# A change to a kernel

A Trainium2 kernel in Tile for eight cores. Each change is traced through the code before it is run; then its result is given, and at the end why.

## The inputs

From the reference program:

~~~python
kernel_name = 'mk_conv_seq_d2_conv_nchw64_80d3bd'
~~~

The reference program's inputs, by name, type and shape, before any split over the cores:

~~~text
x: bfloat16 [16, 64, 128, 128]
L0_conv_w1: bfloat16 [64, 64, 20, 20]
L1_conv_w1: bfloat16 [64, 64, 3, 3]
L1_conv_w2: bfloat16 [64, 64, 3, 3]
L1_conv_bn0_g: bfloat16 [64]
L1_conv_bn0_b: bfloat16 [64]
L1_conv_bn0_m: bfloat16 [64]
L1_conv_bn0_v: bfloat16 [64]
L1_conv_bn1_g: bfloat16 [64]
L1_conv_bn1_b: bfloat16 [64]
L1_conv_bn1_m: bfloat16 [64]
L1_conv_bn1_v: bfloat16 [64]
L1_conv_bn2_g: bfloat16 [64]
L1_conv_bn2_b: bfloat16 [64]
L1_conv_bn2_m: bfloat16 [64]
L1_conv_bn2_v: bfloat16 [64]
L1_conv_prelu1_a: bfloat16 [64]
L1_conv_prelu2_a: bfloat16 [64]
~~~

## The kernel

This version passes the check below. Lines that stand in the diff are not repeated here, as marked.

~~~python
from contextlib import ExitStack
import ml_dtypes
import numpy as np
from concourse import mybir
from concourse.bass import AP, Dst, RemoteDMATransfer
from concourse.libnrt import (
    PhysicalAddress,
    get_dma_mask_from_physical,
    logical_to_physical_core_id,
)
N = 128
K1 = 20
def _gauss_matrix(n):
    t = np.arange(-4, 5, dtype=np.float64)
    k = np.exp(-0.5 * t * t)
    k /= k.sum()
    g = np.zeros((n, n))
    for o in range(n):
        for i in range(9):
            g[o, min(max(o + i - 4, 0), n - 1)] += k[i]
    return g
def _tables():
    n = np.arange(N)
# ... lines 24 to 30 stand in the diff
        psi = b + 2 * np.pi * (k1 + k)[None, :] / N
# ... lines 32 to 44 stand in the diff
    c, s = np.cos(ang) @ g.T, np.sin(ang) @ g.T
    phi = (np.einsum('ab,cd->acbd', c[:K1], c[:K1]) - np.einsum('ab,cd->acbd', s[:K1], s[:K1])
           - np.einsum('ab,cd->acbd', s[1:], c[1:]) - np.einsum('ab,cd->acbd', c[1:], s[1:]))
    phi = phi.reshape(K1 * K1, N, N) / (N * N)
    return t1, r, phi, _gauss_matrix(16), _gauss_matrix(64)
G8 = [list(range(8))]
BF = mybir.dt.bfloat16
F32 = mybir.dt.float32
# ... lines 53 to 59 stand in the diff
    "L1_conv_bn1_g", "L1_conv_bn1_b", "L1_conv_bn1_m", "L1_conv_bn1_v",
    "L1_conv_bn2_g", "L1_conv_bn2_b", "L1_conv_bn2_m", "L1_conv_bn2_v",
    "L1_conv_prelu1_a", "L1_conv_prelu2_a",
]
def input_shard_spec():
    return {"x": (("core_a", "core_b", "hbm"), None, None, None)}
def _peer(arm, r):
    lg = arm.logical - arm.logical % 8 + r
    ph = logical_to_physical_core_id(lg, arm.node_id_4)
    pa = PhysicalAddress.from_phys(ph, node_id=arm.node_id_4)
    return pa, get_dma_mask_from_physical(int(arm) % 128, ph)
def _peer_mask_to(arm, r):
    lg = arm.logical - arm.logical % 8 + r
    return get_dma_mask_from_physical(logical_to_physical_core_id(lg, arm.node_id_4), int(arm) % 128)
def _a2a_masks(arm):
    reach = [_peer(arm, r)[1] for r in range(8)]
    free = list(range(16))
    out = [0] * 8
    for r in sorted(range(8), key=lambda r: bin(reach[r]).count("1")):
        pick = [e for e in free if reach[r] >> e & 1][:2]
        out[r] = sum(1 << e for e in pick)
        free = [e for e in free if e not in pick]
    return out
def kernel(tc, ins, outs):
    nc = tc.nc
    out = outs[0]
    x, w1 = ins["x"], ins["L0_conv_w1"]
# ... lines 87 to 118 stand in the diff
        wl = [keep.tile([128, 3, 2, 2, 64], BF, name=f"wl{i}") for i in range(2)]
        wc = [keep.tile([64, 64, 3, 3], BF, name=f"wc{i}") for i in range(2)]
        wr = [keep.tile([64, 3, 3, 64], BF, name=f"wr{i}") for i in range(2)]
        sc = keep.tile([128, 20], F32, name="sc")
# ... lines 123 to 170 stand in the diff
        nc.vector.tensor_mul(q3, s3, P3[:, :, 2])
        nc.vector.tensor_sub(t3, P3[:, :, 1], q3)
        s0, s1, s2 = (sc[:, i : i + 1] for i in range(3))
        t0, tb1, tb2 = (sc[:, i : i + 1] for i in range(3, 6))
        a1, a2 = P[:, 12:13], P[:, 13:14]
        gg = sc[:, 10:12]
        nc.vector.tensor_scalar(gg, P[:, 12:14], 1.0, None, ALU.is_le)
        nc.vector.tensor_scalar(gg, gg, 2.0, -1.0, ALU.mult, ALU.add)
        g1, g2 = sc[:, 10:11], sc[:, 11:12]
        s1g, t1g, s2g, t2g, xs, xo = (sc[:, i : i + 1] for i in range(12, 18))
        nc.vector.tensor_mul(s1g, s1, g1)
        nc.vector.tensor_mul(t1g, tb1, g1)
        nc.vector.tensor_mul(s2g, s2, g2)
        nc.vector.tensor_mul(t2g, tb2, g2)
# ... lines 185 to 408 stand in the diff
                            cc.wait_inc(credit, 2, block_collective=True)
# ... lines 410 to 417 stand in the diff
~~~

## The check

Each version is built for the chip and then run in the instruction-level simulator with its race detector on. The run must end, and the outputs must be finite and agree with the reference within bounds. A version can fail by a data race, a semaphore race, a deadlock, NaN or inf, wrong values, a read of memory that it has not written, or a refusal by the build. The simulator fills memory that was never written with NaN and refuses most reads of bytes that still belong to an earlier tile. Tile gives a tile its slot at its first write; tiles of one tag take their slots in the order in which the code first writes them, while other ready work may be reordered; a deadlock over slots is found when the kernel is built.

## Change 1, to the kernel above

~~~diff
--- before.py
+++ after.py
@@ -24,7 +24,9 @@
     k = np.arange(K1)
     a = 2 * np.pi * np.outer(n, k) / N
     t1 = np.concatenate([np.cos(a), np.sin(a)], 1)
-    r = np.zeros((N, K1, 2, 3, K1))
+    t1 = t1.reshape(64, 2, 40)
+    t1 = np.concatenate([t1, t1], 0)
+    r = np.zeros((N, K1, 2, 2, K1))
     b = 2 * np.pi * np.outer(n, k) / N
     neg = (-k) % K1
     for k1 in range(K1):
@@ -32,13 +34,11 @@
         R = [np.cos(b) - np.sin(psi), -np.sin(b) - np.cos(psi)]
         for cs in range(2):
             p, q = 0.5 * R[cs], 0.5 * R[cs][:, neg]
-            if k1 in (0, 10):
-                r[:, k1, cs, 1] = p + q
-                r[:, k1, cs, 2] = p - q
-            else:
-                r[:, k1, cs, 0] = p
-                r[:, k1, cs, 1] = q
-                r[:, k1, cs, 2] = -q
+            if k1 <= 10:
+                r[:, k1, cs] += p[:, None]
+            if k1 in (0, 10) or k1 > 10:
+                r[:, k1, cs, 0] += q
+                r[:, k1, cs, 1] -= q
     g = _gauss_matrix(N)
     kk = np.arange(K1 + 1)
     ang = 2 * np.pi * np.outer(kk, n) / N
@@ -53,7 +53,17 @@
 ET = mybir.EngineType
 ACTF = mybir.ActivationFunctionType
 ALU = mybir.AluOpType
-BASE = [(5 * j) >> 1 for j in range(8)]
+ST, UN = 26, 29
+def _modes():
+    cols = []
+    for j in range(8):
+        for u in range(ST if j < 7 else UN):
+            k = ST * j + u
+            a, b = divmod(k, K1)
+            na, nb = (-a) % K1, (-b) % K1
+            cols.append(k)
+            cols.append(-1 if na * K1 + nb == k or a == 0 else na * K1 + nb)
+    return cols + [-1, -1]
 NS = 3
 VECS = [
     "L1_conv_bn0_g", "L1_conv_bn0_b", "L1_conv_bn0_m", "L1_conv_bn0_v",
@@ -87,32 +97,37 @@
     def const(name, a):
         return nc.inline_tensor(np.ascontiguousarray(a, dtype=np.float32).astype(ml_dtypes.bfloat16), name=name)
     t1_np, r_np, phi_np, gb, gc = _tables()
-    cols = list(range(33)) + list(range(96, 128))
-    basis_np = phi_np[:, :, cols].reshape(4, 100, N, 65).transpose(1, 2, 0, 3)
+    basis_np = np.zeros((424, N, 66))
+    for i, m in enumerate(_modes()):
+        if m >= 0:
+            basis_np[i, :, 0:33] = phi_np[m][:, 0:33]
+            basis_np[i, :, 34:66] = phi_np[m][:, 96:128]
+    basis_np = basis_np.reshape(4, 106, N, 66).transpose(1, 2, 0, 3)
     bd_np = np.zeros((128, 128))
     bd_np[:64, :64] = gc.T
     bd_np[64:, 64:] = gc.T
-    gsel_np = np.zeros((128, 2, 4, 8))
+    gsel_np = np.zeros((4, 8, 2, 2, 2, 4, 2, 8))
     for q in range(4):
-        for b in range(16):
-            for par in range(2):
-                gsel_np[32 * q + b, par, q] = gb[par::2, b]
-    c_t1 = const("c_t1", t1_np)
-    c_rt = const("c_rt", r_np.reshape(128, 2400))
+        for s in range(2):
+            for b in range(16):
+                for par in range(2):
+                    gsel_np[q, b // 2, s, b % 2, par, q, s] = gb[par::2, b]
+    c_t1 = const("c_t1", t1_np.reshape(128, 80))
+    c_rt = const("c_rt", r_np.reshape(128, 1600))
     c_basis = const("c_basis", basis_np)
-    c_misc = const("c_misc", np.concatenate([np.eye(128), bd_np, gsel_np.reshape(128, 64)], 1))
+    c_misc = const("c_misc", np.concatenate([np.eye(128), bd_np, gsel_np.reshape(128, 128)], 1))
     es = ExitStack()
     with es:
         keep = es.enter_context(tc.sbuf_pool(name="keep", bufs=1))
         psum = es.enter_context(tc.psum_pool(name="psum", bufs=1))
         def pa_(tag="pa", bufs=4):
             return psum.tile([128, 512], F32, name="p_" + tag, tag=tag, bufs=bufs)
-        basis = keep.tile([100, N, 4, 65], BF, name="basis")
-        stg = [keep.tile([128, 8, 128], BF, name=f"stg{i}") for i in range(6)]
-        misc = keep.tile([128, 320], BF, name="misc")
+        basis = keep.tile([106, N, 4, 66], BF, name="basis")
+        stg = [keep.tile([128, 4 if i < 2 else 8, 128], BF, name=f"stg{i}") for i in range(7)]
+        misc = keep.tile([128, 384], BF, name="misc")
         ident, bdg = misc[:, 0:128], misc[:, 128:256]
-        gsel = misc[:, 256:320].rearrange("p (a n) -> p a n", a=2)
-        t1 = keep.tile([128, 40], BF, name="t1")
+        gsel = misc[:, 256:384].rearrange("p (a n) -> p a n", a=2)
+        t1 = keep.tile([128, 2, 40], BF, name="t1")
         V = keep.tile([14, 64], BF, name="V")
         V2 = keep.tile([14, 128], BF, name="V2")
         P = keep.tile([128, 14], F32, name="P")
@@ -123,48 +138,76 @@
         xc = keep.tile([128, 66], BF, name="xc")
         hc = keep.tile([128, 65], BF, name="hc")
         c2 = keep.tile([128, 64], BF, name="c2")
-        zt = keep.tile([100, 512], BF, name="zt")
+        zt = keep.tile([106, 512], BF, name="zt")
         tmps = [keep.tile([128, 4, 2, 35], F32, name=f"tmp{i}") for i in range(2)]
+        man = tc.manual_schedule()
+        man.__enter__()
         l0cm = tc.sbuf_pool(name="l0", bufs=1)
         l0 = l0cm.__enter__()
-        xt = l0.tile([128, 128, 128], BF, name="xt")
-        S1 = l0.tile([128, 128, 40], BF, name="S1")
-        rt = l0.tile([128, 20, 2, 60], BF, name="rt")
-        Wt = l0.tile([128, 64, 3, 20], BF, name="Wt")
-        Wn = l0.tile([128, 64, 3, 20], BF, name="Wn")
-        Xs = l0.tile([128, 8, 2, 60], BF, name="Xs")
-        X1 = l0.tile([128, 8, 2, 60], BF, name="X1")
-        Yb = l0.tile([128, 15, 64], BF, name="Yb")
-        Zs = l0.tile([128, 8, 60], BF, name="Zs")
-        Z2 = l0.tile([128, 400], BF, name="Z2")
-        zz = l0.tile([128, 512], BF, name="zz")
-        nc.scalar.dma_start(out=t1[:], in_=c_t1[:])
+        xt = l0.tile([128, 64, 2, 128], BF, name="xt")
+        S1 = l0.tile([128, 40, 128], BF, name="S1")
+        rt = l0.tile([128, 20, 2, 40], BF, name="rt")
+        Wt = l0.tile([128, 64, 49], BF, name="Wt")
+        Xs = l0.tile([128, 8, 2, 2, UN], BF, name="Xs")
+        X1 = l0.tile([128, 8, 2, 2, UN], BF, name="X1")
+        Yb = l0.tile([128, 8, 64], BF, name="Yb")
+        Zs = l0.tile([128, 8, 64], BF, name="Zs")
+        Z2 = l0.tile([128, 424], BF, name="Z2")
+        nc.scalar.dma_start(out=t1[:].rearrange("p a b -> p (a b)"), in_=c_t1[:])
         nc.scalar.dma_start(out=misc[:], in_=c_misc[:])
         for i, wname in enumerate(["L1_conv_w1", "L1_conv_w2"]):
             nc.scalar.dma_start(out=wc[i][:].rearrange("o i a b -> o (i a b)"), in_=ins[wname].rearrange("o i a b -> o (i a b)"))
         for i, v in enumerate(VECS):
-            nc.gpsimd.dma_start(out=V[i : i + 1, :], in_=ins[v].rearrange("(a c) -> a c", a=1))
-        xv = x.rearrange("b c h w -> h (b c) w")
-        for k in range(8):
-            nc.sync.dma_start(out=xt[:, 16 * k : 16 * k + 16, :], in_=xv[:, 16 * k : 16 * k + 16, :])
-        nc.sync.dma_start(out=rt[:].rearrange("p a b c -> p (a b c)"), in_=c_rt[:])
+            eng = nc.gpsimd if i < 9 else nc.scalar
+            eng.dma_start(out=V[i : i + 1, :], in_=ins[v].rearrange("(a c) -> a c", a=1))
+        xv = x.rearrange("b c (h p) w -> b h c (p w)", p=2)
+        chunks = [(b, 16 * k, 16) for k in range(3) for b in range(2)] + [(0, 48, 16), (1, 48, 8), (1, 56, 8)]
+        for n, (b, c0, cn) in enumerate(chunks):
+            nc.sync.dma_start(out=xt[64 * b : 64 * b + 64, c0 : c0 + cn].rearrange("p c a w -> p c (a w)"), in_=xv[b, :, c0 : c0 + cn, :])
+            if n == 5:
+                nc.sync.dma_start(out=rt[:].rearrange("p a b c -> p (a b c)"), in_=c_rt[:])
+        w1f = w1.rearrange("i o a b -> i o (a b)")
         for arm in tc.SwitchCoreId([ET.SP], 128):
-            b0 = BASE[arm.logical % 8]
-            wf = w1.rearrange("i o a b -> i o (a b)")
-            nc.sync.dma_start(out=Wt[0:64].rearrange("p o a b -> p o (a b)"), in_=wf[:, :, b0 * 20 : b0 * 20 + 60])
-            for t in range(3):
-                r = (20 - b0 - t) % 20
-                nc.sync.dma_start(out=Wn[64:128, :, t, :], in_=w1[:, :, r, :])
+            k0 = ST * (arm.logical % 8)
+            ex = [k - k0 for k in range(20, 220, 20) if 0 <= k - k0 < UN]
+            lo = min([20] + [28 - u for u in ex])
+            nc.sync.dma_start(out=Wt[0:64, :, 0:UN], in_=w1f[:, :, k0 : k0 + UN])
+            if k0 == 0:
+                nc.sync.dma_start(out=Wt[64:128, :, 28:48], in_=w1f[:, :, 0:20])
+                nc.sync.dma_start(out=Wt[64:128, :, 8:28], in_=w1f[:, :, 380:400])
+            else:
+                nc.sync.dma_start(out=Wt[64:128, :, lo:49], in_=w1f[:, :, 372 - k0 + lo : 421 - k0])
         for k in range(16):
             nc.sync.dma_start(out=basis[:, 8 * k : 8 * k + 8], in_=c_basis[:, 8 * k : 8 * k + 8])
+        s1n = [0]
+        def stage1(n):
+            b, c0, cn = chunks[n]
+            for h in range(0, cn, 8):
+                ps = pa_("pa")
+                for j in range(8):
+                    for p in range(2):
+                        nc.tensor.matmul(ps[:, 40 * j : 40 * j + 40], lhsT=xt[64 * b : 64 * b + 64, c0 + h + j, p, :], rhs=t1[64 * b : 64 * b + 64, p, :], start=p == 0, stop=p == 1)
+                bc = 64 * b + c0 + h
+                dst = S1[:, :, bc : bc + 8].rearrange("p k n -> p n k")
+                src = ps[:, 0:320].rearrange("p (n k) -> p n k", n=8)
+                (nc.scalar.copy if s1n[0] % 2 else nc.vector.tensor_copy)(dst, src)
+                s1n[0] += 1
+        eps = sc[:, 9:10]
+        nc.vector.memset(eps, 1e-5)
+        nc.vector.memset(Z2[:, 422:424], 0.0)
+        nc.vector.memset(xc[:], 0.0)
+        for i in range(2):
+            nc.gpsimd.memset(wl[i][:], 0.0)
+            nc.gpsimd.tensor_copy(wr[i][:], wc[i][:].rearrange("o i a b -> o b a i"))
+        for n in range(4):
+            stage1(n)
         pv = pa_("pb")
         nc.vector.tensor_copy(V2[:, 0:64], V[:])
         nc.vector.tensor_copy(V2[:, 64:128], V[:])
         nc.tensor.matmul(pv[:, 0:14], lhsT=V2[:], rhs=ident[0:14, 0:14], start=True, stop=True)
         nc.vector.tensor_copy(P[:], pv[:, 0:14])
         P3 = P[:, 0:12].rearrange("p (k f) -> p k f", k=3)
-        s3, t3, q3, eps = sc[:, 0:3], sc[:, 3:6], sc[:, 6:9], sc[:, 9:10]
-        nc.vector.memset(eps, 1e-5)
+        s3, t3, q3 = sc[:, 0:3], sc[:, 3:6], sc[:, 6:9]
         nc.scalar.activation(q3, P3[:, :, 3], ACTF.Sqrt, bias=eps)
         nc.vector.reciprocal(q3, q3)
         nc.vector.tensor_mul(s3, q3, P3[:, :, 0])
@@ -185,224 +228,242 @@
         nc.vector.tensor_mul(xs, s0, g2)
         nc.vector.tensor_mul(xo, s0, tb2)
         nc.vector.tensor_sub(xo, t0, xo)
+        nc.vector.tensor_scalar(xc[:, 1:65], xc[:, 1:65], t0, None, ALU.add)
         for i in range(2):
-            nc.gpsimd.memset(wl[i][:], 0.0)
-            nc.gpsimd.tensor_copy(wr[i][:], wc[i][:].rearrange("o i a b -> o b a i"))
-            wcv = wr[i][:]
+            pA, pB = pa_("pb"), pa_("pb")
+            idn = ident[0:64, 0:64]
             for kx in range(3):
-                pw = pa_("pb")
-                idn = ident[0:64, 0:64]
-                nc.tensor.matmul(pw[:, 0:64], lhsT=wcv[:, kx, 0:2, :].rearrange("p a i -> p (a i)"), rhs=idn, start=True, stop=True)
-                nc.tensor.matmul(pw[:, 64:128], lhsT=wcv[:, kx, 1:3, :].rearrange("p a i -> p (a i)"), rhs=idn, start=True, stop=True)
-                nc.tensor.matmul(pw[0:64, 128:192], lhsT=wcv[:, kx, 2, :], rhs=idn, start=True, stop=True)
-                nc.tensor.matmul(pw[64:128, 128:192], lhsT=wcv[:, kx, 0, :], rhs=idn, start=True, stop=True)
-                for dst, src, h in (
-                    (wl[i][:, kx, 0, 0, :], pw[:, 0:64], slice(0, 128)),
-                    (wl[i][:, kx, 1, 1, :], pw[:, 64:128], slice(0, 128)),
-                    (wl[i][0:64, kx, 1, 0, :], pw[0:64, 128:192], slice(0, 64)),
-                    (wl[i][64:128, kx, 0, 1, :], pw[64:128, 128:192], slice(64, 128)),
-                ):
-                    if i:
-                        nc.vector.tensor_scalar(dst, src, g1[h], None, ALU.mult)
-                    else:
-                        nc.vector.tensor_copy(dst, src)
-        nc.vector.memset(xc[:], 0.0)
-        nc.vector.tensor_scalar(xc[:, 1:65], xc[:, 1:65], t0, None, ALU.add)
+                wk = wr[i][:, kx]
+                c = slice(64 * kx, 64 * kx + 64)
+                d = slice(192 + 64 * kx, 256 + 64 * kx)
+                nc.tensor.matmul(pA[:, c], lhsT=wk[:, 0:2, :].rearrange("p a i -> p (a i)"), rhs=idn, start=True, stop=True)
+                nc.tensor.matmul(pA[:, d], lhsT=wk[:, 1:3, :].rearrange("p a i -> p (a i)"), rhs=idn, start=True, stop=True)
+                nc.tensor.matmul(pB[0:64, c], lhsT=wk[:, 2, :], rhs=idn, start=True, stop=True)
+                nc.tensor.matmul(pB[64:128, c], lhsT=wk[:, 0, :], rhs=idn, start=True, stop=True)
+            f, lo, hi = slice(0, 128), slice(0, 64), slice(64, 128)
+            for dst, src, h in (
+                (wl[i][:, :, 0, 0, :], pA[:, 0:192], f),
+                (wl[i][:, :, 1, 1, :], pA[:, 192:384], f),
+                (wl[i][lo, :, 1, 0, :], pB[lo, 0:192], lo),
+                (wl[i][hi, :, 0, 1, :], pB[hi, 0:192], hi),
+            ):
+                src = src.rearrange("p (k o) -> p k o", k=3)
+                if i:
+                    nc.vector.tensor_scalar(dst, src, g1[h], None, ALU.mult)
+                else:
+                    nc.vector.tensor_copy(dst, src)
+        def conv(ps, i, src):
+            for kx in range(3):
+                for sl in range(2):
+                    nc.tensor.matmul(ps, lhsT=wl[i][:, kx, sl].rearrange("p a o -> p (a o)"), rhs=src(kx, sl), start=kx + sl == 0, stop=kx + sl == 3)
+        stage1(4)
+        stage1(5)
         pc = pa_("pb")
-        for kx in range(3):
-            for sl in range(2):
-                nc.tensor.matmul(pc[:, 0:65], lhsT=wl[0][:, kx, sl].rearrange("p a o -> p (a o)"), rhs=xc[:, sl : sl + 65], start=kx + sl == 0, stop=kx + sl == 3)
+        conv(pc[:, 0:65], 0, lambda kx, sl: xc[:, sl : sl + 65])
         nc.scalar.activation(hc[:], pc[:, 0:65], ACTF.Identity, bias=t1g, scale=s1g)
         nc.vector.scalar_tensor_tensor(hc[:], hc[:], a1, hc[:], ALU.mult, ALU.max)
         nc.vector.memset(hc[0:64, 0:1], 0.0)
         nc.vector.memset(hc[64:128, 64:65], 0.0)
+        stage1(6)
         pc = pa_("pb")
-        for kx in range(3):
-            for sl in range(2):
-                nc.tensor.matmul(pc[:, 0:64], lhsT=wl[1][:, kx, sl].rearrange("p a o -> p (a o)"), rhs=hc[:, sl : sl + 64], start=kx + sl == 0, stop=kx + sl == 3)
+        conv(pc[:, 0:64], 1, lambda kx, sl: hc[:, sl : sl + 64])
         nc.scalar.activation(c2[:], pc[:, 0:64], ACTF.Identity, bias=t2g, scale=s2g)
         nc.vector.scalar_tensor_tensor(c2[:], c2[:], a2, c2[:], ALU.mult, ALU.max)
         nc.vector.tensor_scalar(c2[:], c2[:], g2, None, ALU.mult)
-        for i in range(6):
-            ts = 0 if i == 0 else 60 if i == 5 else 8
+        def prefill(i, eng):
+            n = 2 if i < 2 else 4
+            ts = 0 if i == 0 else 60 if i == 6 else 8
             for b in range(2):
                 for par in range(2):
-                    eng = nc.vector if (b + par) % 2 else nc.gpsimd
                     dst = stg[i][64 * b : 64 * b + 64].rearrange("p (t a) w -> p t a w", a=2)[:, :, par, 35:93]
-                    src = c2[64 * par : 64 * par + 64, ts : ts + 4].unsqueeze(2).to_broadcast([64, 4, 58])
+                    src = c2[64 * par : 64 * par + 64, ts : ts + n].unsqueeze(2).to_broadcast([64, n, 58])
                     eng.tensor_copy(dst, src)
-        for k in range(16):
-            ps = pa_("pa")
-            for j in range(8):
-                nc.tensor.matmul(ps[:, 40 * j : 40 * j + 40], lhsT=xt[:, 8 * k + j, :], rhs=t1[:], start=True, stop=True)
-            dst = S1[:, 8 * k : 8 * k + 8, :].rearrange("p a b -> p (a b)")
-            if k % 2:
-                nc.scalar.copy(dst, ps[:, 0:320])
-            else:
-                nc.vector.tensor_copy(dst, ps[:, 0:320])
-        pX = [pa_("pb"), pa_("pb")]
-        ops = []
-        for k1 in range(20):
-            kn = (20 - k1) % 20
+        for i in range(5):
+            prefill(i, nc.gpsimd)
+        stage1(7)
+        stage1(8)
+        pX = pa_("pb")
+        for n, k1 in enumerate(range(20)):
             for cs in range(2):
-                lhsT = S1[:, :, cs * 20 + k1]
-                if k1 not in (0, 10):
-                    ops.append((k1, lhsT, rt[:, k1, cs, 0:20].unsqueeze(1).to_broadcast([128, 2, 20])))
-                ops.append((kn, lhsT, rt[:, k1, cs, 20:60]))
-        seen = set()
-        last = {r // 10: n for n, (r, _, _) in enumerate(ops)}
-        for n, (r, lhsT, rhs) in enumerate(ops):
-            h = r // 10
-            nc.tensor.matmul(pX[h][:, 40 * (r % 10) : 40 * (r % 10) + 40], lhsT=lhsT, rhs=rhs, start=h not in seen, stop=last[h] == n, skip_group_check=True)
-            seen.add(h)
+                r = min(k1, 20 - k1)
+                dst = pX[:, 0:440].rearrange("p (e k) -> p e k", e=2)[:, :, 20 * r : 20 * r + 20]
+                nc.tensor.matmul(dst, lhsT=S1[:, 20 * cs + k1, :], rhs=rt[:, k1, cs, :], start=n + cs == 0, stop=n + cs == 20, skip_group_check=True)
         for h in range(2):
-            v = pX[h][:, 0:400].rearrange("p (g t e k) -> p g t e k", g=2, t=5, e=2)
-            for b in range(2):
-                for e in range(2):
-                    for o in range(2):
-                        dst = Xs[64 * e : 64 * e + 64, 4 * h + o : 4 * h + o + 3 : 2, b, :].rearrange("p g (t k) -> p g t k", t=3)
-                        src = v[64 * b : 64 * b + 64, :, 2 * o : 2 * o + 3, e, :]
-                        if e:
-                            nc.scalar.copy(dst, src)
-                        else:
-                            nc.vector.tensor_copy(dst, src)
-        for t in range(3):
-            nc.gpsimd.tensor_copy(Wt[64:128, :, t, 0:1], Wn[64:128, :, t, 0:1])
-            nc.gpsimd.tensor_copy(Wt[64:128, :, t, 1:20], Wn[64:128, :, t, 19:0:-1])
-        nc.vector.memset(zz[:], 0.0)
+            for s in range(2):
+                for b in range(2):
+                    dst = Xs[64 * h : 64 * h + 64, :, s, b, :]
+                    v = pX[64 * b : 64 * b + 64, 220 * (h ^ s) : 220 * (h ^ s) + 211]
+                    src = AP(v.tensor, v.offset, [v.ap[0], [ST, 8], [1, UN]])
+                    sg = -1.0 if (h, s) == (0, 1) else 1.0
+                    if b:
+                        nc.scalar.mul(dst, src, sg)
+                    else:
+                        nc.vector.tensor_scalar(dst, src, sg, None, ALU.mult)
         with tc.collective(replica_groups=G8, shared_outs=[X1[:]], sems=1) as cc:
             for arm in tc.SwitchCoreId([ET.Pool], 128):
                 me, ms = arm.logical % 8, _a2a_masks(arm)
                 tr = []
                 for r in range(8):
                     pa, _ = _peer(arm, r)
-                    src = Xs[:, r].rearrange("p b m -> p (b m)")
-                    tr.append(RemoteDMATransfer(dma_engine_mask=ms[r], src=src, dst=Dst(X1[:, me].rearrange("p b m -> p (b m)"), rid=pa.rid, pnc=pa.pnc, write_sem=cc.sems[0].sem)))
+                    src = Xs[:, r].rearrange("p s b m -> p (s b m)")
+                    tr.append(RemoteDMATransfer(dma_engine_mask=ms[r], src=src, dst=Dst(X1[:, me].rearrange("p s b m -> p (s b m)"), rid=pa.rid, pnc=pa.pnc, write_sem=cc.sems[0].sem)))
                 cc.remote_dma_fused(tr)
             cc.wait_inc(cc.sems[0], 16, acquire=[X1[:]])
+        for arm in tc.SwitchCoreId([ET.DVE], 128):
+            k0 = ST * (arm.logical % 8)
+            for u in range(UN):
+                if (k0 + u) % 20 == 0:
+                    nc.vector.tensor_copy(Wt[64:128, :, 48 - u : 49 - u], Wt[64:128, :, 28 - u : 29 - u])
+        prefill(5, nc.gpsimd)
+        prefill(6, nc.gpsimd)
         pY = [pa_("pa"), pa_("pa")]
-        for h in range(2):
-            nc.tensor.matmul(pY[h][:], lhsT=zz[:, 0:128], rhs=zz[:], start=True, stop=False, skip_group_check=True)
-        X1v = X1[:].rearrange("p r b m -> p (r b) m")
-        for m in range(60):
-            g, q, t, k = m // 4, m % 4, m // 20, m % 20
-            nc.tensor.matmul(pY[g // 8][32 * q : 32 * q + 16, 64 * (g % 8) : 64 * (g % 8) + 64], lhsT=X1v[:, :, m], rhs=Wt[:, :, t, k], start=False, stop=True, skip_group_check=True)
+        X1v = X1[:].rearrange("p r s b m -> p (r s b) m")
+        for u in range(UN):
+            g, q = u // 4, u % 4
+            for h in range(2):
+                nc.tensor.matmul(pY[h][32 * q : 32 * q + 32, 64 * g : 64 * g + 64], lhsT=X1v[64 * h : 64 * h + 64, :, u], rhs=Wt[64 * h : 64 * h + 64, :, 48 - u if h else u], start=True, stop=True)
+        Ya = l0.tile([128, 512], F32, name="Ya")
         Yf = Yb[:].rearrange("p g o -> p (g o)")
-        nc.vector.tensor_copy(Yf[:, 0:512], pY[0][:])
-        nc.scalar.copy(Yf[:, 512:960], pY[1][:, 0:448])
+        for p, lo, hi in ((128, 0, 256), (128, 256, 448), (32, 448, 512)):
+            nc.scalar.copy(Ya[0:p, lo:hi], pY[1][0:p, lo:hi])
+            nc.vector.tensor_add(Yf[0:p, lo:hi], Ya[0:p, lo:hi], pY[0][0:p, lo:hi])
         pZ = pa_("pb")
-        for g in range(15):
+        for g in range(8):
+            k, n = (128, 64) if g < 7 else (32, 16)
             for par in range(2):
-                nc.tensor.matmul(pZ[64 * par : 64 * par + 64, 32 * g : 32 * g + 32], lhsT=Yb[:, g, :], rhs=gsel[:, par, :], start=True, stop=True)
+                nc.tensor.matmul(pZ[64 * par : 64 * par + 64, 64 * g : 64 * g + n], lhsT=Yb[0:k, g, :], rhs=gsel[0:k, par, 0:n], start=True, stop=True)
         zsv = Zs[:].rearrange("p r m -> p m r")
-        pzv = pZ[:, 0:480].rearrange("p (m r) -> p m r", r=8)
-        nc.vector.tensor_copy(zsv[:, 0:30], pzv[:, 0:30])
-        nc.scalar.copy(zsv[:, 30:60], pzv[:, 30:60])
-        with tc.collective(replica_groups=G8, shared_outs=[Z2[:]], sems=1) as cc:
+        pzv = pZ[:, 0:464].rearrange("p (m r) -> p m r", r=8)
+        nc.vector.tensor_copy(zsv[:, 0:26], pzv[:, 0:26])
+        nc.scalar.copy(zsv[:, 26:58], pzv[:, 26:58])
+        with tc.collective(replica_groups=G8, shared_outs=[Z2[:, 0:422]], sems=1) as cc:
             for arm in tc.SwitchCoreId([ET.Pool], 128):
                 me, ms = arm.logical % 8, _a2a_masks(arm)
-                f = 20 * (me % 2)
+                n = 58 if me == 7 else 52
                 tr = []
                 for r in range(8):
                     pa, _ = _peer(arm, r)
-                    dst = Z2[:, BASE[me] * 20 + f : BASE[me] * 20 + 60]
-                    tr.append(RemoteDMATransfer(dma_engine_mask=ms[r], src=Zs[:, r, f:60], dst=Dst(dst, rid=pa.rid, pnc=pa.pnc, write_sem=cc.sems[0].sem)))
+                    dst = Z2[:, 52 * me : 52 * me + n]
+                    tr.append(RemoteDMATransfer(dma_engine_mask=ms[r], src=Zs[:, r, 0:n], dst=Dst(dst, rid=pa.rid, pnc=pa.pnc, write_sem=cc.sems[0].sem)))
                 cc.remote_dma_fused(tr)
-            cc.wait_inc(cc.sems[0], 16, acquire=[Z2[:]])
+            cc.wait_inc(cc.sems[0], 16, acquire=[Z2[:, 0:422]])
         pT = pa_("pb")
         for m in range(4):
-            nc.tensor.matmul(pT[0:100, 128 * m : 128 * m + 128], lhsT=Z2[:, 100 * m : 100 * m + 100], rhs=bdg, start=True, stop=True)
-        nc.vector.tensor_copy(zt[:, 0:256], pT[0:100, 0:256])
-        nc.scalar.copy(zt[:, 256:512], pT[0:100, 256:512])
+            nc.tensor.matmul(pT[0:106, 128 * m : 128 * m + 128], lhsT=Z2[:, 106 * m : 106 * m + 106], rhs=bdg, start=True, stop=True)
+        nc.vector.tensor_copy(zt[:, 0:256], pT[0:106, 0:256])
+        nc.scalar.copy(zt[:, 256:512], pT[0:106, 256:512])
         l0cm.__exit__(None, None, None)
         img = es.enter_context(tc.sbuf_pool(name="img", bufs=1, reuse_waits="tile"))
-        slots = [img.tile([128, 7, 1024], BF, name=f"slot{i}") for i in range(NS)]
         xr = [img.tile([128, 64, 74], BF, name=f"xr{i}") for i in range(2)]
         xb = [img.tile([128, 66, 2, 38], BF, name=f"xb{i}") for i in range(2)]
         hb = [img.tile([128, 65, 74], BF, name=f"hb{i}") for i in range(2)]
+        slots = [img.tile([128, 7, 1024], BF, name=f"slot{i}") for i in range(NS)]
         for b in range(2):
-            nc.gpsimd.memset(xr[b][:, :, 33:40], 0.0)
+            xb2 = xb[b][:].rearrange("p v k w -> p v (k w)")
+            nc.gpsimd.memset(xr[b][:, :, 33:39], 0.0)
             nc.gpsimd.memset(xr[b][:, :, 72:74], 0.0)
-            nc.vector.tensor_scalar(xr[b][:, :, 33:40], xr[b][:, :, 33:40], t2g, None, ALU.add)
-            nc.vector.memset(xb[b][:, 0:66:65], 0.0)
-            nc.vector.memset(xb[b][:, 1:65, 0, 0:1], 0.0)
-            nc.vector.memset(xb[b][:, 1:65, 1, 37:38], 0.0)
-            nc.vector.memset(xb[b][:, 1:65, 0, 37:38], 0.0)
-            nc.vector.memset(xb[b][:, 1:65, 1, 0:1], 0.0)
-            nc.vector.tensor_scalar(xb[b][:, 1:65, 0, 37:38], xb[b][:, 1:65, 0, 37:38], t0, None, ALU.add)
-            nc.vector.tensor_scalar(xb[b][:, 1:65, 1, 0:1], xb[b][:, 1:65, 1, 0:1], t0, None, ALU.add)
             nc.gpsimd.memset(hb[b][:, :, 0:74:73], 0.0)
-        def inverse(c):
-            r0 = 0 if c == 0 else 8 * c + 2
-            n = 10 if c == 0 else 6 if c == 15 else 8
-            pl, pr = pa_("pa"), pa_("pa")
-            for m in range(4):
-                nc.tensor.matmul(pl[:, 0 : n * 33], lhsT=zt[:, 128 * m : 128 * m + 128], rhs=basis[:, r0 : r0 + n, m, 0:33], start=m == 0, stop=m == 3)
-            for m in range(4):
-                nc.tensor.matmul(pr[:, 0 : n * 32], lhsT=zt[:, 128 * m : 128 * m + 128], rhs=basis[:, r0 : r0 + n, m, 33:65], start=m == 0, stop=m == 3)
+            nc.gpsimd.memset(xb2[:, 0:66:65], 0.0)
+            nc.gpsimd.memset(xb2[:, 1:65, 0:76:75], 0.0)
+            nc.gpsimd.memset(xb2[:, 1:65, 34:40], 0.0)
+            nc.vector.tensor_scalar(xr[b][:, :, 33:39], xr[b][:, :, 33:39], t2g, None, ALU.add)
+            nc.vector.tensor_scalar(xb2[:, 1:65, 34:40], xb2[:, 1:65, 34:40], t0, None, ALU.add)
+        def inverse(r0, n, first):
+            if n <= 6:
+                groups = [(0, n, pa_("pa"))]
+            else:
+                groups = [(0, 4, pa_("pa")), (4, n - 4, pa_("pa"))]
+            for d, k, p in groups:
+                for m in range(4):
+                    nc.tensor.matmul(p[:, 0 : k * 66], lhsT=zt[:, 128 * m : 128 * m + 128], rhs=basis[:, r0 + d : r0 + d + k, m, :], start=m == 0, stop=m == 3)
             tt, nt = r0 // 2, n // 2
-            for b in range(2):
-                for par in range(2):
-                    lo = xr[b][64 * par : 64 * par + 64, tt : tt + nt, 0:33]
-                    ro = xr[b][64 * par : 64 * par + 64, tt : tt + nt, 40:72]
-                    li = pl[64 * b : 64 * b + 64, 0 : n * 33].rearrange("p (t a w) -> p t a w", a=2, w=33)[:, :, par, :]
-                    ri = pr[64 * b : 64 * b + 64, 0 : n * 32].rearrange("p (t a w) -> p t a w", a=2, w=32)[:, :, par, :]
-                    h = slice(64 * par, 64 * par + 64)
-                    if par:
-                        nc.scalar.activation(lo, li, ACTF.Identity, bias=t2g[h], scale=g2[h])
-                    else:
-                        nc.vector.tensor_scalar(lo, li, g2[h], t2g[h], ALU.mult, ALU.add)
-                    nc.vector.tensor_scalar(ro, ri, g2[h], t2g[h], ALU.mult, ALU.add)
-                src = xr[b][:, tt : tt + nt, 0:72].rearrange("p t (k w) -> p t k w", k=2)
-                nc.vector.tensor_scalar(xb[b][:, 1 + tt : 1 + tt + nt, :, 1:37], src, xs, xo, ALU.mult, ALU.add)
-        def convs(s, st):
-            u0, n = (0, 5) if s == 0 else (4 * s + 1, 4)
+            for d, k, p in groups:
+                ta, tk = tt + d // 2, k // 2
+                for b in range(2):
+                    for par in range(2):
+                        h = slice(64 * par, 64 * par + 64)
+                        src = p[64 * b : 64 * b + 64, 0 : k * 66].rearrange("p (t a k w) -> p t a k w", a=2, k=2, w=33)[:, :, par]
+                        v = xr[b][h, ta, :]
+                        dst = AP(v.tensor, v.offset, [v.ap[0], [74, tk], [39, 2], [1, 33]])
+                        v = xb[b][h, 1 + ta, 0, :]
+                        dstb = AP(v.tensor, v.offset + 1, [v.ap[0], [76, tk], [41, 2], [1, 33]])
+                        if first:
+                            if par:
+                                nc.scalar.activation(dstb, src, ACTF.Identity, bias=t0[h], scale=s0[h])
+                            else:
+                                nc.vector.tensor_scalar(dstb, src, s0[h], t0[h], ALU.mult, ALU.add)
+                        elif par:
+                            nc.scalar.activation(dst, src, ACTF.Identity, bias=t2g[h], scale=g2[h])
+                        else:
+                            nc.vector.tensor_scalar(dst, src, g2[h], t2g[h], ALU.mult, ALU.add)
+            if first:
+                for d, k, p in groups:
+                    for b in range(2):
+                        for par in range(2):
+                            h = slice(64 * par, 64 * par + 64)
+                            src = p[64 * b : 64 * b + 64, 0 : k * 66].rearrange("p (t a k w) -> p t a k w", a=2, k=2, w=33)[:, :, par]
+                            v = xr[b][h, tt + d // 2, :]
+                            dst = AP(v.tensor, v.offset, [v.ap[0], [74, k // 2], [39, 2], [1, 33]])
+                            if par:
+                                nc.scalar.activation(dst, src, ACTF.Identity, bias=t2g[h], scale=g2[h])
+                            else:
+                                nc.vector.tensor_scalar(dst, src, g2[h], t2g[h], ALU.mult, ALU.add)
+            else:
+                for b in range(2):
+                    src = xr[b][:, tt : tt + nt, 0:72].rearrange("p t (k w) -> p t k w", k=2)
+                    nc.vector.tensor_scalar(xb[b][:, 1 + tt : 1 + tt + nt, :, 1:37], src, xs, xo, ALU.mult, ALU.add)
+        def convs(r0, rows, st):
+            t, nt = r0 // 2, rows // 2
+            u0, n = (0, nt + 1) if r0 == 0 else (t + 1, nt)
             for b in range(2):
                 p1 = pa_("pb")
-                for kx in range(3):
-                    for sl in range(2):
-                        nc.tensor.matmul(p1[:, 0 : n * 72], lhsT=wl[0][:, kx, sl].rearrange("p a o -> p (a o)"), rhs=xb[b][:, u0 + sl : u0 + sl + n, :, kx : kx + 36], start=kx + sl == 0, stop=kx + sl == 3)
+                conv(p1[:, 0 : n * 72], 0, lambda kx, sl: xb[b][:, u0 + sl : u0 + sl + n, :, kx : kx + 36])
                 hv = hb[b][:, u0 : u0 + n, 1:73]
                 nc.scalar.activation(hv, p1[:, 0 : n * 72].rearrange("p (t w) -> p t w", w=72), ACTF.Identity, bias=t1g, scale=s1g)
                 nc.vector.scalar_tensor_tensor(hv, hv, a1, hv, ALU.mult, ALU.max)
-                if s == 0:
+                if r0 == 0:
                     nc.vector.memset(hb[b][0:64, 0:1, :], 0.0)
-                if s == 15:
+                if r0 + rows == N:
                     nc.vector.memset(hb[b][64:128, 64:65, :], 0.0)
             for b in range(2):
                 p2 = pa_("pb")
-                for kx in range(3):
-                    for sl in range(2):
-                        rhs = hb[b][:, 4 * s + sl : 4 * s + sl + 4, :].rearrange("p t (k w) -> p t k w", k=2)[:, :, :, kx : kx + 35]
-                        nc.tensor.matmul(p2[:, 0:280], lhsT=wl[1][:, kx, sl].rearrange("p a o -> p (a o)"), rhs=rhs, start=kx + sl == 0, stop=kx + sl == 3)
-                tmp = tmps[b]
-                skip = xr[b][:, 4 * s : 4 * s + 4, :].rearrange("p t (k w) -> p t k w", k=2)[:, :, :, 0:35]
-                nc.vector.scalar_tensor_tensor(tmp[:], p2[:, 0:280].rearrange("p (t k w) -> p t k w", t=4, k=2), s2g, skip, ALU.mult, ALU.add)
-                nc.vector.scalar_tensor_tensor(tmp[:], tmp[:], a2, tmp[:], ALU.mult, ALU.max)
+                conv(p2[:, 0 : nt * 70], 1, lambda kx, sl: hb[b][:, t + sl : t + sl + nt, :].rearrange("p t (k w) -> p t k w", k=2)[:, :, :, kx : kx + 35])
+                tmp = tmps[b][:, 0:nt]
+                skip = xr[b][:, t : t + nt, :].rearrange("p t (k w) -> p t k w", k=2)[:, :, :, 0:35]
+                nc.vector.scalar_tensor_tensor(tmp, p2[:, 0 : nt * 70].rearrange("p (t k w) -> p t k w", t=nt, k=2), s2g, skip, ALU.mult, ALU.add)
+                nc.vector.scalar_tensor_tensor(tmp, tmp, a2, tmp, ALU.mult, ALU.max)
                 for par in range(2):
                     d = st[64 * b : 64 * b + 64, par, :]
-                    dst = AP(d.tensor, d.offset, [d.ap[0], [256, 4], [93, 2], [1, 35]])
+                    dst = AP(d.tensor, d.offset, [d.ap[0], [256, nt], [93, 2], [1, 35]])
                     h = slice(64 * par, 64 * par + 64)
                     nc.scalar.activation(dst, tmp[h], ACTF.Identity, scale=g2[h])
-        ov = out.rearrange("(k b) c (s t) w -> b s k c (t w)", t=8, b=2)
-        ovc = out.rearrange("(k b) c (s t) w -> b s c k (t w)", t=8, b=2)
+        steps = [(0, 4), (4, 4)] + [(8 * s, 8) for s in range(1, 16)]
+        def need(s):
+            done = 0 if s == 0 else steps[s][0] + 2
+            return done, min(N, steps[s][0] + steps[s][1] + 2) - done
+        inverse(*need(0), True)
+        convs(*steps[0], stg[0])
+        man.__exit__(None, None, None)
+        ov = out.rearrange("(k b) c h w -> b c k (h w)", b=2)
         with tc.collective(replica_groups=G8, shared_outs=[g[:] for g in slots], sems=2 * NS) as cc:
-            inverse(0)
-            for s in range(16):
-                st = stg[0 if s == 0 else 5 if s == 15 else 1 + (s - 1) % 4]
-                convs(s, st)
-                if s < 15:
-                    inverse(s + 1)
+            for s, (r0, rows) in enumerate(steps):
+                st = stg[s if s < 2 else 6 if s == 16 else 2 + (s - 2) % 4]
+                if s:
+                    convs(r0, rows, st)
+                if s < 16:
+                    inverse(*need(s + 1), False)
                 g = slots[s % NS]
                 data, credit = cc.sems[s % NS], cc.sems[NS + s % NS]
                 stf = st[:].rearrange("p a b -> p (a b)")
+                c = slice(128 * r0, 128 * (r0 + rows))
+                e = 128 * rows
                 for arm in tc.SwitchCoreId([ET.Pool, ET.SP], 128):
                     me = arm.logical % 8
                     if me:
                         pa, mask = _peer(arm, 0)
                         if s >= NS:
                             cc.wait_inc(credit, 2, acquire=[g[:]], block_collective=True)
-                        cc.remote_dma(g[:, me - 1, :], stf, remote_sem=data, pid=pa.pnc, routing_id=pa.rid, dma_engine_mask=mask)
+                        cc.remote_dma(g[:, me - 1, 0:e], stf, remote_sem=data, pid=pa.pnc, routing_id=pa.rid, dma_engine_mask=mask)
                     else:
                         if s >= NS:
                             cc.remote_sem_update_broadcast(credit, release=[g[:]])
@@ -410,8 +471,8 @@
                         if s == 0:
                             cc.wait_entry_barrier(synchronizes=[g[:]])
                         for b in range(2):
-                            nc.sync.dma_start(out=ov[b, s, 0], in_=stf[64 * b : 64 * b + 64])
+                            nc.sync.dma_start(out=ov[b, :, 0, c], in_=stf[64 * b : 64 * b + 64])
                         total = sum(bin(_peer_mask_to(arm, r)).count("1") for r in range(1, 8))
                         cc.wait_inc(data, total, acquire=[g[:]])
                         for b in range(2):
-                            nc.sync.dma_start(out=ovc[b, s, :, 1:8], in_=g[64 * b : 64 * b + 64])
+                            nc.sync.dma_start(out=ov[b, :, 1:8, c], in_=g[64 * b : 64 * b + 64, :, 0:e])
~~~

### Trace

1. Hunks in order.
- Tables: `t1` becomes (128, 2, 40); `r` becomes (N, 20, 2, 2, 20).
- `BASE` gives way to `ST, UN = 26, 29` and `_modes()`.
- Constants and `keep` tiles: `basis` [106, N, 4, 66], seven `stg`, `misc` 384 wide, `gsel` 128 wide, `zt` [106, 512].
- `manual_schedule`, new `l0` shapes, input DMAs, `Wt` [128, 64, 49], `stage1` on tag "pa".
- Conv weights in `pA, pB` (tag "pb"), a `conv` helper, `prefill`, `stage1(4)` to `stage1(8)`.
- One `pX` bank, `Xs` with sign, a DVE repair of `Wt`, `pY` split by row half, `Ya`, `pZ`, `Z2`, `pT`.
- `img` pool: new memsets of `xr`, `xb`; `inverse(r0, n, first)`; `convs(r0, rows, st)`; 17 steps; output slices.

2. Modes. 7·26 + 29 = 211 = 10·20 + 11, the rows a = 0..9 whole and a = 10 with b = 0..10. Two columns each give 422, plus two of -1 make 424 = 4·106. `Z2[:, 422:424]` is memset. Senders write `52 * me` for 52 columns; core 7 writes 364..421. Every column has one writer, closed.

3. Stage 1. Chunks cover b = 0 with c 0..47 and 48..63, and b = 1 with 0..47, 48..55, 56..63. For one `ps`, `lhsT=xt[64 * b : ...]` and `rhs=t1[64 * b : ...]` use one row half, so no bank has two row tiles. Each pair is start at p = 0, stop at p = 1 before the next j; the bank-wide clear that the Trainium skill's PSUM page describes hits only finished columns. 40·8 = 320 columns fit.

4. `pX`. r = min(k1, 20 - k1) runs over 0..10; columns 20r..20r+19 in both 220-wide halves, 440 fp32 = 1760 bytes of one bank. Only the first matmul has start; later rows find clear bits and overwrite, then k1 = 11..19 add. `n + cs == 20` holds only at n = 19, cs = 1, the last. The source access reaches 26·7 + 28 = 210, inside 211. The copies by b use different quadrants. Sign: at -k the odd part is negated for h = 0 only, and `(h, s) == (0, 1)` says so.

5. `Wt` partner. Column 48 - u should hold the weight at the negated mode, 420 - k for a, b nonzero; `372 - k0 + lo` puts index 420 - k0 - u there. For b = 0 the index is 400 - k, at column 28 - u, which the DVE copy moves. Core 0: column 28 holds w[0]; u = 0 copies 28 to 48, then u = 20 copies 8 (w[380]) to 28. Core 3 (k0 = 78): u = 2 and 22, `lo` = 6, the source of u = 22. Core 7: u = 18 copies column 10, `lo` = 10. Could column 48 on core 0 be unwritten? The u = 0 copy writes it. Closed.

6. `pY`. h = 0 and h = 1 are different row tiles, each with its own bank, as the PSUM page requires. M = 8·2·2 = 32 fills a quadrant exactly. u = 28 gives g = 7, q = 0: partitions 0..31, columns 448..511, and the `(32, 448, 512)` read takes only those. The add has one PSUM input, `pY[0]`, and `Ya` from SBUF. The g = 7 matmul takes K = 32 and n = 16, so `pZ` columns end at 464 = 58·8, as read.

7. Space. `keep` comes to about 92.7 KB per partition and `img` to 18944 + 20064 + 19240 + 43008 = 101256 bytes; about 194 KB is under 208 KiB by more than 5 KiB. "pa" and "pb" hold four banks each; the live tiles never exceed that in code order, `groups` taking two of "pa".

8. `xr` fill. Basis columns 0..32 are left, 33 is zero, 34..65 right. `[39, 2], [1, 33]` writes `xr` 0..32 and 39..71. The gap is 33..38, and `xr[b][:, :, 33:39]` is filled; 72:74 too. Closed for `xr`.

9. `xb` fill. Is every column that a conv reads written on the first inverse? A row has 76 flat columns. The setup lines give `xb2[:, 0:66:65]` (rows 0 and 65 whole), `xb2[:, 1:65, 0:76:75]` (columns 0 and 75) and `xb2[:, 1:65, 34:40]` (columns 34..39). With `first`, the data comes from `dstb = AP(v.tensor, v.offset + 1, [v.ap[0], [76, tk], [41, 2], [1, 33]])`: columns 1..33 and 42..74. The union is 0..39, 42..74 and 75. Columns 40 and 41 have no writer.

10. Is the stride 41 right, or should the right half begin at 40? The other path copies `xr` 36..71 into half 1 at w = 1..36, so `xr` 39 goes to 38 + 1 + 3 = 42. The stride agrees, and the gap in `xb` is 34..41, eight columns, of which six are filled.

11. Does a later write cover it before the read? `need(0)` gives done = 0 and n = min(128, 6) = 6, so `inverse(0, 6, True)` makes one group with tk = 3, `xb` rows 1..3. Its `first` tail writes `xr` only; the `xs, xo` rewrite of `1:37` is in the `else`. The next inverse starts at r0 = 6, row 4. Rows 1..3 never receive columns 40 and 41.

12. The read. `convs(*steps[0], stg[0])` has r0 = 0, rows 4: nt = 2, u0 = 0, n = 3. Its rhs `xb[b][:, u0 + sl : u0 + sl + n, :, kx : kx + 36]` spans rows 0..2 and 1..3. Half 1 at kx = 0 takes w = 0..35, flat 38..73, which includes 40 and 41 in rows 1, 2 (and 3 for sl = 1). All cores run it, on any schedule. `img` opens after `l0cm.__exit__`; `xr` and `xb` come first, so if `img` reuses the freed `l0` range, `xb` falls where `xt` and `S1` lay. The bytes are an earlier tile's or never written.

13. Remaining places. Steps run (0,4), (4,4), (8,8)..(120,8). `need(1)` is (6, 4), `need(2)` (10, 8), `need(16)` (122, 6), so rows end at 128. Stage 16 uses `stg[6]`; 2..15 rotate over four; the rotation's semaphore lines match the old form with `e = 128 * rows`. No earlier fault shows.

14. Weighing. The collectives, `Wt` and PSUM sharing trace clean. The certain fault is the first conv reading `xb` columns 40 and 41, filled only up to 39. It is met at the first `conv` of `convs`, before arithmetic can carry NaN to an output, so a refused read of unwritten or stale bytes is the expected first failure.

Verdict before the run: it reads memory that it has not written, or goes out of bounds (chance of passing: 4 in 100).

### Result

The version read memory that it had not written, or went out of bounds.

~~~text
concourse.bass_interp.WorkerFailure: Worker process crashed during simulation: 1 (exit code 1), 2 (exit code 1), 3 (exit code 1), 4 (exit code 1), 5 (exit code 1), 6 (exit code 1), 7 (exit code 1), 8 (exit code 1)
Worker 1 raised RuntimeError: Attempt to read data for sbuf tensor xb0_1463 (id: 44) accessed memory that's potentially conflicting with
- xt_131 (line 147, id: 32)
(The other workers' errors are in this exception's `raised`, and on stderr.)
~~~

## Trying a fix

Steps 9 to 12 found this fault. The message's xb0 is `xb[0]`, whose first `conv` reads flat columns 40 and 41 of rows 1 to 3, still bytes of `xt`. All eight workers crashed, and worker 1's text names the tiles. Both fill lines must reach column 41.

~~~diff
--- before.py
+++ after.py
@@ -366,7 +366,7 @@
             nc.gpsimd.memset(xb2[:, 0:66:65], 0.0)
             nc.gpsimd.memset(xb2[:, 1:65, 0:76:75], 0.0)
-            nc.gpsimd.memset(xb2[:, 1:65, 34:40], 0.0)
+            nc.gpsimd.memset(xb2[:, 1:65, 34:42], 0.0)
             nc.vector.tensor_scalar(xr[b][:, :, 33:39], xr[b][:, :, 33:39], t2g, None, ALU.add)
-            nc.vector.tensor_scalar(xb2[:, 1:65, 34:40], xb2[:, 1:65, 34:40], t0, None, ALU.add)
+            nc.vector.tensor_scalar(xb2[:, 1:65, 34:42], xb2[:, 1:65, 34:42], t0, None, ALU.add)
         def inverse(r0, n, first):
             if n <= 6:
~~~

With `34:42` the fill meets the data at 1..33 and 42..74, so every column of rows 1 to 3 is written, and 40 and 41 hold `t0` as the padding should. Later rows overwrite them through `1:37` with the same meaning. No tile, bank or semaphore is added. The remaining risk is a second fault in the later steps or collectives, or a bound on the values, which the early crash hid. Chance of passing: 80 in 100.

The patched version passed the check.

The pass confirms the cause: with both fills widened, the refused read is gone and no second fault shows. It does not test either line alone or the patched version on a chip. The patch cures the fault, adds no ordering and gives up no part of the change. Another place to mend is the `first` tail of `inverse`, where the `xs`, `xo` rewrite of `1:37` could run too before the conv (not run); it would write again the columns that `dstb` has already filled.

## Why change 1 failed

The rule, from the check's description, is that the simulator refuses most reads of bytes that still belong to an earlier tile, so here the new owner must write each byte before the `conv` reads it. Before the change, the `1:37` rewrite ran for every image row (1..64) and wrote w = 2 and 3 of half 1. A chip would convolve leftover bytes into the first output rows (not run).

The trace in hindsight. The forecast before the run was right. Steps 9 to 12 decided it, and they hold: the union "0..39, 42..74 and 75", then the read "flat 38..73, which includes 40 and 41". Recounting the gap, the rows 1..3, `need(0)` with n = 6 and the 101256 bytes of `img` gives the same numbers. Step 12 made the overlay conditional ("if `img` reuses the freed `l0` range"); the message settles that for `xb0` and `xt`. The trace named no second fault, and the patched version's pass showed none.

To carry over. When a first-call path writes a padded buffer directly instead of through the copy that used to cover every column, list the columns of all its writers against the row width and the widest read. Here the fill width that suited `xr` (six) was two short for `xb` (eight).
